# A change to a kernel

A Trainium2 kernel in raw Bass. Each change is traced through the code before it is run; then its result is given, and at the end why.

## The inputs

From the reference program:

~~~python
kernel_name = 'mk_xattn_ffn_d4_seqx_r8_2db85e'
~~~

The reference program's inputs, by name, type and shape:

~~~text
x: float32 [8, 256, 128]
ctx_1024: float32 [8, 512, 128]
fside_1x1xSxS2_0: float32 [1, 1, 256, 512]
mask_Bx1xSxS2_ik1: int32 [8, 1, 256, 512]
mask_BxS2_ik0: int32 [8, 512]
L0_xattn_Wq: float32 [128, 128]
L0_xattn_bq: float32 [128]
L0_xattn_Wk: float32 [128, 128]
L0_xattn_bk: float32 [128]
L0_xattn_Wv: float32 [128, 128]
L0_xattn_bv: float32 [128]
L0_xattn_Wo: float32 [128, 128]
L0_xattn_bo: float32 [128]
L0_ffn_gate_w: float32 [128, 8]
L0_ffn_w1: float32 [8, 128, 512]
L0_ffn_w2: float32 [8, 512, 128]
L1_xattn_Wq: float32 [128, 128]
L1_xattn_Wk: float32 [128, 128]
L1_xattn_Wv: float32 [128, 128]
L1_xattn_Wo: float32 [128, 128]
L1_ffn_ln_w: float32 [128]
L1_ffn_Wg: float32 [128, 8]
L1_ffn_bg: float32 [8]
L1_ffn_W1a: float32 [8, 128, 512]
L1_ffn_b1a: float32 [8, 512]
L1_ffn_W1b: float32 [8, 128, 512]
L1_ffn_b1b: float32 [8, 512]
L1_ffn_W2: float32 [8, 512, 128]
L1_ffn_b2: float32 [8, 128]
L2_xattn_ln_gamma: float32 [128]
L2_xattn_ln_beta: float32 [128]
L2_xattn_w_q: float32 [128, 1024]
L2_xattn_w_kv: float32 [128, 2048]
L2_xattn_w_out: float32 [1024, 128]
L2_xattn_b_out: float32 [128]
L2_xattn_gate: float32 [1]
L2_ffn_gate_w: float32 [128, 8]
L2_ffn_gate_b: float32 [8]
L2_ffn_w1: float32 [8, 128, 512]
L2_ffn_b1: float32 [8, 512]
L2_ffn_w2: float32 [8, 512, 128]
L2_ffn_b2: float32 [8, 128]
L3_xattn_wq: float32 [128, 16, 8]
L3_xattn_wk: float32 [128, 16, 8]
L3_xattn_wv: float32 [128, 16, 8]
L3_xattn_wo: float32 [16, 8, 128]
L3_ffn_W_base: float32 [128, 128]
L3_ffn_b_base: float32 [128]
L3_ffn_W_enc: float32 [8, 128, 32]
L3_ffn_b_enc: float32 [8, 32]
L3_ffn_W_dec: float32 [8, 32, 128]
L3_ffn_b_dec: float32 [8, 128]
L3_ffn_W_down: float32 [8, 128, 64]
L3_ffn_b_down: float32 [8, 64]
L3_ffn_W_up: float32 [8, 64, 128]
L3_ffn_b_up: float32 [8, 128]
L3_ffn_connected_idx: int32 [8]
~~~

## The kernel

This version passes the check below. Parts that the changes do not touch are left out, as marked.

~~~python
from contextlib import ExitStack
import numpy as np
import concourse.bass as bass
from concourse import mybir
F32 = mybir.dt.float32
BF16 = mybir.dt.bfloat16
I32 = mybir.dt.int32
ALU = mybir.AluOpType
ACT = mybir.ActivationFunctionType
AX = mybir.AxisListType
P = 128
B, S, D = 8, 256, 128
S2 = 512
QC, KC = S // P, S2 // P
TILES = B * QC
TOK = B * S
KTOK = B * S2
# ... lines 18 to 20 left out
def wait(eng, sem, value):
    if isinstance(value, int) and value <= 0:
        return
    eng.wait_ge(sem, value)
class Phase:
    def __init__(self, nc, name):
        self.nc, self.name, self.stack, self.sems = nc, name, ExitStack(), []
    def sb(self, name, shape, dt=F32):
        return self.stack.enter_context(self.nc.sbuf_tensor(f"{self.name}_{name}", shape, dt))
# ... lines 30 to 42 left out
        self.eng, self.sem, self.n = eng, sem, 0
# ... lines 44 to 51 left out
HEADS = 16
# ... lines 53 to 60 left out
def setup_phase(nc, core, dram):
    ph = Phase(nc, "setup")
    ctx = ph.sb("ctx", [P, KTOK // P, D])
    x_in, ctx_in, made, cleared, tr, cp, filled, rows_in = (ph.sem(n) for n in (
# ... lines 65 to 135 left out
def looped(eng, count, body):
    body(0)
    with eng.Fori(1, count) as it:
        body(it)
def project_phase(nc, core, dram, layer, held):
    ph = Phase(nc, f"proj{layer}")
# ... lines 142 to 341 left out
            dve.sem_inc(s["normed"], 1)
# ... lines 343 to 375 left out
UNIT = 8
UNITS = B * HEADS // UNIT
RING = 4
GROUP = 4
LAST = UNITS + 3
def core_phase(nc, core, dram, layer, held):
    ph = Phase(nc, f"core{layer}")
# ... lines 383 to 386 left out
    pT = [ph.sb(f"pT{g}", [P, GROUP, KC, S]) for g in range(2)]
# ... lines 388 to 391 left out
    mT = [ph.sb(f"mT{u}", [3 * UNIT, S], BF16) for u in range(2)]
    uT = [ph.sb(f"uT{g}", [P, S]) for g in range(2)]
    rec = ph.sb("rec", [P, QC, HEADS])
# ... lines 395 to 404 left out
    A, Bk, C, Dk, M = core.ps[0:2], core.ps[2:4], core.ps[4], core.ps[5:7], core.ps[7]
    SH, NO = 7, 3
    def steps(eng, step):
        for n in range(RING):
            step(n, n, 0)
        with eng.Fori(1, UNITS // RING) as it:
            for n in range(RING):
                step(it * RING + n, n, it)
        for n in range(UNITS, LAST):
            step(n, n % RING, n // RING)
    def has(n, lag):
        return not isinstance(n, int) or 0 <= n - lag < UNITS
    with nc.Block() as block:
        @block.sync
        def _(sp):
            sp.wait_ge(s["zeroed"], 2 * RING)
            def load(n, r, q):
                hf = r % 2
                b = q * 2 + r // 2
                wait(sp, s["pv"], q * (2 * RING) + (2 * r - 2 * (RING - 1)))
                h = slice(hf * UNIT, hf * UNIT + UNIT)
                sp.dma_start(ks[r][0:USED, :, :], core.kd[:, h, bass.ds(b * S2, S2)]).then_inc(s[f"in{r}"], 16)
                sp.dma_start(qs[r][0:USED, :, :], core.qd[:, h, bass.ds(b * S, S)]).then_inc(s[f"in{r}"], 16)
                sp.dma_start(vs[r][:, :, :, :], core.vd[bass.ds(b, 1), :, :, h, :].rearrange("o p k h d -> (o p) k h d")
                             ).then_inc(s[f"in{r}"], 16)
                if masked and hf == 0:
                    sp.dma_start(mrow[r // 2][:, :, :], core.mrd[bass.ds(b, 1)].rearrange("o p q k -> (o p) q k")
                                 ).then_inc(s[f"mrow_in{r // 2}"], 16)
                if masked and hf == 1:
                    sp.dma_start(mcol[r // 2][:, :, :], core.mcd[bass.ds(b, 1)].rearrange("o p k q -> (o p) k q")
                                 ).then_inc(s[f"mcol_in{r // 2}"], 16)
            def step(n, r, it):
                if not isinstance(n, int) or RING - 1 <= n < UNITS - 1:
                    load(n + 1, (r + 1) % RING, it + 1 if r == RING - 1 else it)
                if has(n, 1):
                    u, r1 = (r - 1) % 2, (r - 1) % RING
                    sp.wait_ge(s["m_cp"], n)
                    for i in range(3):
                        sp.dma_start(qs[r1][SHIFT_ROW + i:SHIFT_ROW + i + 1, :, :], mT[u][i * UNIT:i * UNIT + UNIT, :]
                                     ).then_inc(s[f"shift_in{r1}"], 16)
# ... lines 445 to 459 left out
        def _(pe):
            def step(n, r, it):
                r2, r3 = (r - 2) % RING, (r - 3) % RING
                q2 = it - (1 if r < 2 else 0)
                for j in range(UNIT):
# ... lines 465 to 471 left out
                    if has(n, 2):
# ... lines 473 to 476 left out
                        for hf in range(2):
                            wait(pe, s["exped"], n * 16 + (2 * j + hf - 1 - 32))
                            for k in range(2):
                                kc, o = 2 * hf + k, Bk[hf][:, k * S:k * S + S]
# ... lines 481 to 495 left out
                    if j in (1, 5):
                        lag, g, rr = (3, 1, r3) if j == 1 else (2, 0, r2)
                        if has(n, lag):
# ... lines 499 to 501 left out
                            for k in range(KC):
                                for i in range(GROUP):
                                    ins = pe.matmul(C[32 * i:32 * i + DH + 1, 0:S], vs[rr][:, k, g * GROUP + i, :],
                                                    pT[g][:, i, k, :], start=(k == 0), stop=(k == KC - 1),
                                                    skip_group_check=True)
# ... lines 507 to 518 left out
                    if r % 2 == 0 and has(n, 3):
                        bt = it * 2 + (r - 4) // 2
# ... lines 521 to 534 left out
        def _(act):
            def step(n, r, it):
                for j in range(UNIT):
                    if has(n, 2):
                        g = j // GROUP
                        if j % GROUP == 0:
                            wait(act, s["pv"], n * 2 + (g + 1 - 6))
                        for hf in range(2):
                            act.wait_ge(s["s2"], n * 16 + (2 * j + hf + 1 - 32))
                            act.activation(pT[g][:, j % GROUP, 2 * hf:2 * hf + 2, :],
                                           Bk[hf][:, :].rearrange("p (k q) -> p k q", k=2), ACT.Exp).then_inc(s["exped"], 1)
                    if j == 3 and has(n, 1):
                        u = (r - 1) % 2
                        act.wait_ge(s["m_tr"], n)
                        r3 = (r - 3) % RING
                        wait(act, s[f"shift_in{r3}"], it * 48 + (48 if r == 3 else 0))
                        act.activation(mT[u][:, :], M[0:3 * UNIT, 0:S], ACT.Copy).then_inc(s["m_cp"], 1)
                    if j in (1, 5):
                        lag, g = (3, 1) if j == 1 else (2, 0)
                        if has(n, lag):
                            G = n * 2 + (g - 2 * lag)
                            act.wait_ge(s["pv"], G + 1)
                            wait(act, s["u_tr"], G - 1)
                            act.activation(uT[g][:, :], C[:, 0:S], ACT.Copy).then_inc(s["u_cp"], 1)
                    if j == 5 and r % 2 == 0 and has(n, 3):
                        bt = it * 2 + (r - 4) // 2
                        act.wait_ge(s["a_tr"], bt + 1)
                        act.activation(attT[:, :], M[:, 0:S], ACT.Copy).then_inc(s["a_cp"], 1)
            steps(act, step)
        @block.vector
        def _(dve):
# ... lines 566 to 579 left out
                dve.sem_inc(s["m3_ready"], 1)
            def step(n, r, it):
                for j in range(UNIT):
                    if has(n, 0):
                        u = r % 2
                        if masked and j == 0 and u == 0:
                            dve.wait_ge(s[f"mrow_in{r // 2}"], it * 16 + 16)
                        for q in range(QC):
                            dve.wait_ge(s["s1"], n * 16 + (2 * j + q + 1))
                            if masked or biased:
                                dve.sem_inc(s["seen"], 1)
                            if masked or biased:
                                other = mrow[r // 2][:, q, :] if masked else held.frow[:, q, :]
                                dve.tensor_tensor_reduce(junk[:, q, :], A[q][:, :], other, 1.0, -3.4e38, ALU.add, ALU.max,
                                                         mx[u][:, q, j:j + 1]).then_inc(s["maxed"], 1)
                            else:
                                dve.tensor_reduce(mx[u][:, q, j:j + 1], A[q][:, :], AX.X, ALU.max).then_inc(s["maxed"], 1)
                    if j == 3 and r % 2 == 0 and has(n, 3):
                        bt = it * 2 + (r - 4) // 2
                        dve.wait_ge(s["u_tr"], bt * 4 + 4)
                        wait(dve, s["a_tr"], bt)
                        for q in range(QC):
                            d = Dk[q][:, :].rearrange("p (h c) -> p h c", c=32)
                            dve.reciprocal(rec[:, q, :], d[:, :, DH:DH + 1].rearrange("p h c -> p (h c)")
                                           ).then_inc(s["norm_ch"], 1)
                        dve.wait_ge(s["norm_ch"], bt * 2 + 2)
                        for q in range(QC):
                            d = Dk[q][:, :].rearrange("p (h c) -> p h c", c=32)
                            ins = dve.tensor_tensor(att[:, q, :].rearrange("p (h c) -> p h c", h=HEADS), d[:, :, 0:DH],
                                                    bc_last(rec[:, q, :], DH), ALU.mult)
                        ins.then_inc(s["normed"], 1)
                    if j == 7 and r % 2 == 0 and has(n, 3):
                        bt = it * 2 + (r - 4) // 2
                        dve.wait_ge(s["wo"], bt + 1)
                        xb = core.xs[:, bass.ds(bt * QC, QC), :]
                        dve.tensor_tensor(xb, M[:, 0:S].rearrange("p (q d) -> p q d", q=QC), xb, ALU.add).then_inc(s["added"], 1)
                if has(n, 0):
                    shift(n, r % 2, it)
# ... lines 618 to 620 left out
    held = Core()
    with ExitStack() as ctx:
        held.wo = ctx.enter_context(nc.sbuf_tensor(f"wo{layer}", [P, D], F32))
# ... lines 624 to 628 left out
EXPERTS = 8
# ... lines 630 to 636 left out
def gate_phase(nc, core, dram, layer, held):
    ph = Phase(nc, f"gate{layer}")
# ... lines 639 to 645 left out
    tot, rec = ph.sb("tot", [P, TILES]), ph.sb("rec", [P, TILES])
# ... lines 647 to 658 left out
    with nc.Block() as block:
        @block.sync
        def _(sp):
            sp.dma_start(gw[:, :], dram[g_name]).then_inc(s["w_in"], 16)
            if layer:
                sp.dma_start(gb[:, :], rows(dram[b_name])).then_inc(s["w_in"], 16)
                sp.dma_start(b2[:, :], dram[f"L{layer}_ffn_b2"]).then_inc(s["w_in"], 16)
            if layer == 1:
                sp.dma_start(lnw[:, :], rows(dram["L1_ffn_ln_w"])).then_inc(s["w_in"], 16)
# ... lines 668 to 670 left out
        def _(pool):
            pool.memset(tri[:, :, :], 1.0).then_inc(s["made"], 1)
            pool.wait_ge(s["made"], 1)
            pool.affine_select(out=tri[:, :, :], in_=tri[:, :, :], compare_op=ALU.is_ge, fill=0.0, base=-1,
                               pattern=[[1, EXPERTS], [-1, EXPERTS]], channel_multiplier=0).then_inc(s["made"], 1)
# ... lines 676 to 679 left out
        def _(pe):
# ... lines 681 to 685 left out
            pe.wait_ge(s["normed"], 1)
            for t in range(4):
                wait(pe, s["xT_cp"], t - 1)
                for k in range(4):
                    ins = pe.transpose(core.ps[4 + t % 2][:, k * P:k * P + P], core.xn[:, 4 * t + k, :], core.ident[:, :])
                ins.then_inc(s["xT"], 1)
            pe.wait_ge(s["xT_cp"], 4)
            pe.wait_ge(s["w_in"], 16 * w_count)
# ... lines 694 to 697 left out
            if layer:
                pe.wait_ge(s["weighed"], 1)
                for t in range(4):
                    wait(pe, s["wT_cp"], t - 1)
                    for k in range(4):
                        ins = pe.transpose(core.ps[4 + t % 2][0:EXPERTS, k * P:k * P + P], held.we[:, 4 * t + k, :], core.ident[:, :])
                    ins.then_inc(s["wT"], 1)
                for t in range(4):
                    pe.wait_ge(s["wT_cp"], t + 1)
# ... lines 707 to 712 left out
        def _(act):
# ... lines 714 to 717 left out
            for t in range(4):
                act.wait_ge(s["xT"], t + 1)
                act.activation(core.xnT[:, t * 512:t * 512 + 512], core.ps[4 + t % 2][:, :], ACT.Copy).then_inc(s["xT_cp"], 1)
            act.wait_ge(s["shifted"], 1)
            act.activation(pr[:, :, :], lg[:, :, :], ACT.Exp).then_inc(s["exped"], 1)
            if layer:
                for t in range(4):
                    act.wait_ge(s["wT"], t + 1)
                    act.activation(weT[:, t * 512:t * 512 + 512], core.ps[4 + t % 2][0:EXPERTS, :], ACT.Copy
                                   ).then_inc(s["wT_cp"], 1)
        @block.vector
        def _(dve):
            chain = Chain(dve, s["ch"])
            layer_norm(dve, s["pw_go"], s["pw_done"], chain, core, (xc, sq, st), 0)
            if layer == 1:
                dve.wait_ge(s["w_in"], 16 * w_count)
                chain(dve.tensor_tensor(sq[:, :, :], core.xn[:, :, :], core.xn[:, :, :], ALU.mult))
                chain(dve.tensor_reduce(st[:, 2, :], sq[:, :, :], AX.X, ALU.add))
                dve.tensor_scalar(st[:, 3, :], st[:, 2, :], 1.0 / D, float(np.finfo(np.float32).eps), ALU.mult, ALU.add
                                  ).then_inc(s["pw_go"], 1)
                dve.wait_ge(s["pw_done"], 2)
                chain(dve.tensor_tensor(xc[:, :, :], core.xn[:, :, :], bc_last(st[:, 4, :], D), ALU.mult))
                chain(dve.tensor_tensor(core.xn[:, :, :], xc[:, :, :], over_tiles(lnw[:, :]), ALU.mult))
            dve.sem_inc(s["normed"], 1)
            dve.wait_ge(s["logits"], 1)
            dve.wait_ge(s["w_in"], 16 * w_count)
# ... lines 744 to 749 left out
            if layer:
# ... lines 751 to 754 left out
                dve.wait_ge(s["made"], 2)
# ... lines 756 to 761 left out
            dve.wait_ge(s["exped"], 1)
# ... lines 763 to 769 left out
            if layer:
                for t in range(4):
                    dve.wait_ge(s["b2_mm"], t + 1)
                    xb = core.xs[:, 4 * t:4 * t + 4, :]
# ... lines 774 to 776 left out
def experts_phase(nc, core, dram, layer, held):
    ph = Phase(nc, f"experts{layer}")
# ... lines 779 to 791 left out
    with nc.Block() as block:
        @block.sync
        def _(sp):
            for e in range(EXPERTS):
                for i, n in enumerate(in_names):
                    sp.dma_start(w1[i][:, e, :], dram[n][e]).then_inc(s[f"w_in{e}"], 16)
                sp.dma_start(w2[:, e, :, :], dram[out_name][e].rearrange("(c p) d -> p c d", p=P)).then_inc(s[f"w_in{e}"], 16)
        @block.tensor
        def _(pe):
            def turn(tb):
                for e in range(EXPERTS + 1):
                    if e < EXPERTS:
                        pe.wait_ge(s[f"w_in{e}"], 16 * n_w)
# ... lines 805 to 811 left out
                    if e > 0:
                        i = tb * EXPERTS + (e - 1)
                        wait(pe, s["added"], i * 4 - 4)
# ... lines 815 to 840 left out
        def _(dve):
            def add(tb, e):
                dve.wait_ge(s["down"], tb * (EXPERTS * 4) + (e * 4 + 4))
                wait(dve, s["added"], tb * (EXPERTS * 4) + e * 4)
                for t in range(4):
                    xt = core.xs[:, bass.ds(tb * 4 + t, 1), :].rearrange("p o d -> p (o d)")
                    w = held.we[:, bass.ds(tb * 4 + t, 1), e:e + 1].rearrange("p o e -> p (o e)")
                    dve.scalar_tensor_tensor(out=xt, in0=outs[e % 2][:, t * P:t * P + P], scalar=w, in1=xt,
                                             op0=ALU.mult, op1=ALU.add).then_inc(s["added"], 1)
            def turn(tb):
                for e in range(EXPERTS):
                    if gated:
                        for f in range(FC):
# ... lines 854 to 856 left out
                            dve.scalar_tensor_tensor(out=h[e % 2][:, f, :], in0=banks[(f * UP + 1) % 4][:, :],
                                                     scalar=held.b1[1][:, e * FC + f:e * FC + f + 1],
                                                     in1=act_a[f % 2][:, :], op0=ALU.add, op1=ALU.mult).then_inc(s["h_ready"], 1)
# ... lines 860 to 865 left out
    held = Core()
    with ExitStack() as ctx:
        held.we = ctx.enter_context(nc.sbuf_tensor(f"we{layer}", [P, TILES, EXPERTS], F32))
        held.b1 = [ctx.enter_context(nc.sbuf_tensor(f"b1_{layer}{i}", [P, EXPERTS * FC], F32)) for i in range(2)]
# ... lines 870 to 873 left out
def choose_phase(nc, core, dram, held):
    ph = Phase(nc, "choose0")
# ... lines 876 to 881 left out
    R = B * EXPERTS
# ... lines 883 to 914 left out
def routed_phase(nc, core, dram, held):
    ph = Phase(nc, "routed0")
# ... lines 917 to 927 left out
    with nc.Block() as block:
        @block.sync
        def _(sp):
            for e in range(EXPERTS):
                sp.dma_start(w1[:, e, :], dram["L0_ffn_w1"][e]).then_inc(s[f"w_in{e}"], 16)
                sp.dma_start(w2[:, e, :, :], dram["L0_ffn_w2"][e].rearrange("(c p) d -> p c d", p=P)).then_inc(s[f"w_in{e}"], 16)
        @block.gpsimd
        def _(pool):
            pool.iota(iota_i[:, :], pattern=[[1, CAP]], base=0, channel_multiplier=0).then_inc(s["made"], 1)
        @block.vector
        def _(dve):
            dve.wait_ge(s["made"], 1)
            dve.tensor_copy(iota[:, :], iota_i[:, :]).then_inc(s["made"], 1)
            dve.wait_ge(s["made"], 2)
# ... lines 942 to 957 left out
            for b in range(B):
                dve.wait_ge(s["sum"], b + 1)
                xb = core.xs[:, QC * b:QC * b + QC, :]
                dve.tensor_tensor(xb, core.ps[6 + b % 2][:, 0:S].rearrange("p (q d) -> p q d", q=QC), xb, ALU.add
                                  ).then_inc(s["added"], 1)
        @block.tensor
        def _(pe):
# ... lines 965 to 978 left out
            for p in range(PAIRS):
                for j in range(2):
                    e = 2 * p + j
                    pe.wait_ge(s[f"w_in{e}"], 32)
# ... lines 983 to 999 left out
            for b in range(B):
                wait(pe, s["added"], b - 1)
# ... lines 1002 to 1007 left out
        def _(act):
            for b in range(B):
# ... lines 1010 to 1012 left out
                for q in range(QC):
                    i = b * QC + q
                    act.wait_ge(s["back_tr"], i + 1)
                    act.activation(back[:, b, :, q * P:q * P + P], core.ps[2 + i % 2][:, :].rearrange("p (e t) -> p e t", e=PAIRS),
                                   ACT.Copy).then_inc(s["back_cp"], 1)
# ... lines 1018 to 1025 left out
    held = Core()
    with ExitStack() as ctx:
        held.we = ctx.enter_context(nc.sbuf_tensor("we0", [P, TILES, EXPERTS], F32))
        held.slot = ctx.enter_context(nc.sbuf_tensor("slot0", [P, QC, B * EXPERTS], F32))
        held.b1 = []
# ... lines 1031 to 1035 left out
def adapters_phase(nc, core, dram):
    ph = Phase(nc, "adapt3")
# ... lines 1038 to 1052 left out
    before = ph.sb("before", [P, B, AD])
    same = ph.sb("same", [P, AD, AD])
# ... lines 1055 to 1061 left out
    with nc.Block() as block:
        @block.sync
        def _(sp):
            def load(dst, src, sem="w_in"):
                sp.dma_start(dst, src).then_inc(s[sem], 16)
# ... lines 1067 to 1078 left out
        def _(pool):
            pool.iota(iota_i[:, :], pattern=[[1, AD]], base=0, channel_multiplier=0).then_inc(s["made"], 1)
            pool.memset(tri[:, :, :], 1.0).then_inc(s["made"], 1)
            pool.memset(ad[:, :, :], 1.0).then_inc(s["made"], 1)
            pool.wait_ge(s["made"], 3)
            pool.affine_select(out=tri[:, :, :], in_=tri[:, :, :], compare_op=ALU.is_ge, fill=0.0, base=-1,
                               pattern=[[1, AD], [-1, AD]], channel_multiplier=0).then_inc(s["made"], 1)
            power(pool, core, st, s["pw_go"], s["pw_done"], 0)
        @block.tensor
        def _(pe):
            pe.wait_ge(s["vec_in"], 48)
            pe.transpose(core.ps[7][:, 0:NV], vec_rows[:, :], core.ident[0:NV, 0:NV]).then_inc(s["vecT"], 1)
            pe.wait_ge(s["normed"], 1)
            for t in range(4):
                wait(pe, s["xT_cp"], t - 1)
                for k in range(4):
                    ins = pe.transpose(core.ps[4 + t % 2][:, k * P:k * P + P], core.xn[:, 4 * t + k, :], core.ident[:, :])
                ins.then_inc(s["xT"], 1)
            pe.wait_ge(s["xT_cp"], 4)
            pe.wait_ge(s["w_in"], 16 * 8)
# ... lines 1099 to 1111 left out
            pe.matmul(core.ps[6][:, 0:B * AD], core.ones[:, :], part[:, :, :], start=True, stop=True).then_inc(s["loss_mm"], 1)
# ... lines 1113 to 1124 left out
            for b in range(B):
                wait(pe, s["added"], b - 1)
                for q in range(QC):
                    o, t = core.ps[2 + b % 2][:, q * P:q * P + P], slice((b * QC + q) * P, (b * QC + q + 1) * P)
                    pe.matmul(o, core.xnT[:, t], wbase[:, :], start=True, stop=False)
# ... lines 1130 to 1134 left out
        def _(act):
            act.wait_ge(s["vecT"], 1)
            act.activation(vec[:, :], core.ps[7][:, 0:NV], ACT.Copy).then_inc(s["vec_cp"], 1)
            for t in range(4):
                act.wait_ge(s["xT"], t + 1)
                act.activation(core.xnT[:, t * 512:t * 512 + 512], core.ps[4 + t % 2][:, :], ACT.Copy).then_inc(s["xT_cp"], 1)
# ... lines 1141 to 1154 left out
            for k in range(2):
                act.activation(adT[:, 4 * k:4 * k + 4, :], core.ps[4 + k][0:AD + 1, :].rearrange("p (b t) -> p b t", b=4), ACT.Copy
                               ).then_inc(s["adT_cp"], 1)
            act.wait_ge(s["masks"], 2)
            for tb in range(TB):
                for c in range(4):
                    act.wait_ge(s["down"], tb * 4 + c + 1)
                    for k in range(2):
                        b = 2 * tb + k
                        act.activation(mid[c][:, b * S:b * S + S], core.ps[c % 2][:, k * S:k * S + S], ACT.Relu,
                                       bias=mbias[:, c, b:b + 1], scale=mask[:, c, b:b + 1]).then_inc(s["mid"], 1)
        @block.vector
        def _(dve):
            chain = Chain(dve, s["ch"])
            layer_norm(dve, s["pw_go"], s["pw_done"], chain, core, (xc, sq, st), 0)
            dve.sem_inc(s["normed"], 1)
            dve.wait_ge(s["xT_cp"], 4)
            dve.wait_ge(s["vec_cp"], 1)
            for tb in range(TB):
                for n in range(AD):
# ... lines 1175 to 1177 left out
                    dve.scalar_tensor_tensor(out=diff[n % 2][:, :], in0=core.ps[2 + n % 2][:, :], scalar=vec[:, 2 + n:3 + n],
                                             in1=core.xnT[:, tb * 512:tb * 512 + 512], op0=ALU.add, op1=ALU.subtract
                                             ).then_inc(s["diff"], 1)
            dve.wait_ge(s["w_in"], 16 * 8)
            dve.wait_ge(s["made"], 4)
            chain(dve.tensor_copy(cidx[:, :], cidx_i[:, :]))
            chain(dve.tensor_copy(iota[:, :], iota_i[:, :]))
            chain(dve.tensor_tensor(same[:, :, :], bc_last(iota[:, :], AD), over_tiles(cidx[:, :], AD), ALU.is_equal))
            dve.wait_ge(s["loss_mm"], 1)
            chain(dve.tensor_copy(loss[:, :, :], core.ps[6][:, 0:B * AD].rearrange("p (b n) -> p b n", b=B)))
            chain(dve.tensor_reduce(least[:, :], loss[:, :, :], AX.X, ALU.min))
            chain(dve.tensor_tensor(loss[:, :, :], loss[:, :, :], bc_last(least[:, :], AD), ALU.is_equal))
            four = [P, B, AD, AD]
            chain(dve.tensor_tensor(cube[:, :, :, :], loss[:, :, :].rearrange("p b (o n) -> p b o n", o=1).to_broadcast(four),
                                    tri[:, :, :].rearrange("p (b n) m -> p b n m", b=1).to_broadcast(four), ALU.mult))
            chain(dve.tensor_reduce(before[:, :, :], cube[:, :, :, :], AX.X, ALU.add))
            chain(dve.tensor_scalar(before[:, :, :], before[:, :, :], 0.0, None, ALU.is_equal))
            chain(dve.tensor_tensor(loss[:, :, :], loss[:, :, :], before[:, :, :], ALU.mult))
            chain(dve.tensor_tensor(cube[:, :, :, :], loss[:, :, :].rearrange("p b (o n) -> p b o n", o=1).to_broadcast(four),
                                    same[:, :, :].rearrange("p (b m) n -> p b m n", b=1).to_broadcast(four), ALU.mult))
            chain(dve.tensor_reduce(ad[:, :, 0:AD].rearrange("p b m -> p b m"), cube[:, :, :, :], AX.X, ALU.add))
            dve.sem_inc(s["chosen"], 1)
            for half in range(2):
                p = slice(64 * half, 64 * half + 64)
                chain(dve.tensor_copy(mask[p, :, :], ad[p, :, 0:AD].rearrange("p b (c m) -> p m c b", m=2)[:, half, :, :]))
            dve.sem_inc(s["masks"], 1)
            dve.tensor_tensor(mbias[:, :, :], mask[:, :, :], bc_last(vec[:, 2 + AD:NV], B), ALU.mult).then_inc(s["masks"], 1)
            for b in range(B):
                dve.wait_ge(s["out"], b + 1)
                xb = core.xs[:, QC * b:QC * b + QC, :]
                dve.tensor_tensor(xb, core.ps[2 + b % 2][:, 0:S].rearrange("p (q d) -> p q d", q=QC), xb, ALU.add
                                  ).then_inc(s["added"], 1)
    ph.close()
DW = 64
INNER = HEADS * DW
HP = HEADS // 2
def wide_norm_phase(nc, core, dram, held):
    ph = Phase(nc, "wnorm")
# ... lines 1216 to 1240 stand in the diff
                for k in range(4):
                    ins = pe.transpose(core.ps[4 + t % 2][:, k * P:k * P + P], core.xn[:, 4 * t + k, :], core.ident[:, :])
# ... lines 1243 to 1248 stand in the diff
                act.wait_ge(s["xT"], t + 1)
                act.activation(core.xnT[:, t * 512:t * 512 + 512], core.ps[4 + t % 2][:, :], ACT.Copy).then_inc(s["xT_cp"], 1)
        @block.vector
        def _(dve):
            chain = Chain(dve, s["ch"])
            layer_norm(dve, s["pw_go"], s["pw_done"], chain, core, (xc, sq, st), 0)
            layer_norm(dve, s["pw_go"], s["pw_done"], chain, core, (xc, sq, st), 1)
            dve.wait_ge(s["w_in"], 64)
            chain(dve.tensor_tensor(xc[:, :, :], core.xn[:, :, :], over_tiles(gamma[:, :]), ALU.mult))
            chain(dve.tensor_tensor(core.xn[:, :, :], xc[:, :, :], over_tiles(beta[:, :]), ALU.add))
            dve.sem_inc(s["normed"], 1)
            dve.wait_ge(s["tanh"], 1)
            chain(dve.tensor_scalar(bo[:, :], bo[:, :], held.tanh[:, 0:1], None, ALU.mult))
            chain(dve.tensor_tensor(core.xs[:, :, :], core.xs[:, :, :], over_tiles(bo[:, :]), ALU.add))
# ... lines 1263 to 1276 stand in the diff
    m3 = ph.sb("m3", [P, QC, 2, 3])
    mT = [ph.sb(f"mT{r}", [P, S], BF16) for r in range(R2)]
# ... lines 1279 to 1311 stand in the diff
            pool.affine_select(out=pick[:, :, :], in_=pick[:, :, :], compare_op=ALU.is_ge, fill=0.0, base=0,
                               pattern=[[-3, 2], [0, P]], channel_multiplier=1).then_inc(s["picked"], 1)
# ... lines 1314 to 1347 stand in the diff
                    pe.wait_ge(s["exped"], n * 4 - 8)
                    pe.wait_ge(s["v_cp"], n - 2)
                    wait(pe, s["normed"], n - 3)
# ... lines 1351 to 1373 stand in the diff
                        pe.wait_ge(s["m3_ready"], n)
                        wait(pe, s["q_cp"], n + 1 if has(n, 0) else N)
# ... lines 1376 to 1405 stand in the diff
                                           Bk[half][:, :].rearrange("p (c q) -> p c q", c=2), ACT.Exp).then_inc(s["exped"], 1)
                    if h == 0 and has(n, 1):
                        act.wait_ge(s["m_tr"], n)
                        wait(act, s["s2"], n * 4 - 8)
                        act.activation(mT[(k - 1) % R2][0:6, :], J[1][0:6, 0:S], ACT.Copy).then_inc(s["m_cp"], 1)
# ... lines 1411 to 1425 stand in the diff
                if has(n, 1):
                    for h in range(2):
# ... lines 1428 to 1437 stand in the diff
                    wait(dve, s["m_tr"], n - 1)
                    def link(ins, i):
                        ins.then_inc(s["shift_ch"], 1)
                        dve.wait_ge(s["shift_ch"], n * SH + (i - SH))
                    link(dve.tensor_scalar(mneg[:, :, :], m, -1.0, None, ALU.mult), 1)
                    link(dve.tensor_copy(mp[0][:, :, :], mneg[:, :, :]), 2)
                    link(dve.tensor_copy(m3[:, :, :, 0], mp[0][:, :, :]), 3)
                    link(dve.tensor_tensor(mrest[:, :, :], mneg[:, :, :], mp[0][:, :, :], ALU.subtract), 4)
                    link(dve.tensor_copy(mp[1][:, :, :], mrest[:, :, :]), 5)
# ... lines 1447 to 1469 stand in the diff
        wide_norm_phase(nc, core, dram, held)
        wide_core_phase(nc, core, dram, held)
SUBLAYERS = ("attn0", "ffn0", "attn1", "ffn1", "attn2", "ffn2", "attn3", "ffn3")
def build(nc, dram, out, phases=SUBLAYERS):
    core = Core()
    with ExitStack() as ctx:
        def sb(name, shape, dt=F32):
            return ctx.enter_context(nc.sbuf_tensor(name, shape, dt))
        core.xs, core.xn = sb("xs", [P, TILES, D]), sb("xn", [P, TILES, D])
        core.ctxT, core.xnT = sb("ctxT", [P, KTOK]), sb("xnT", [P, TOK])
        core.ident, core.identb = sb("ident", [P, P]), sb("identb", [P, P], BF16)
        core.half = sb("half", [P, TILES])
        core.ones = sb("ones", [P, P])
        core.ps = [ctx.enter_context(nc.psum_tensor(f"ps{i}", [P, 512], F32)) for i in range(8)]
        core.kd = nc.dram_tensor("k_rows", [USED, HEADS, KTOK], BF16, kind="Internal").ap()
        core.qd = nc.dram_tensor("q_rows", [USED, HEADS, TOK], BF16, kind="Internal").ap()
        core.vd = nc.dram_tensor("v_rows", [B, P, KC, HEADS, DH + 1], F32, kind="Internal").ap()
        core.mrd = nc.dram_tensor("mask_rows", [B, P, QC, S2], BF16, kind="Internal").ap()
        core.mcd = nc.dram_tensor("mask_cols", [B, P, KC, S], BF16, kind="Internal").ap()
        setup_phase(nc, core, dram)
        for ph in phases:
            if ph == "attn2":
                wide_attention(nc, core, dram)
            elif ph.startswith("attn"):
                attention(nc, core, dram, int(ph[4:]))
            elif ph in ("ffn1", "ffn2"):
                top2_ffn(nc, core, dram, int(ph[3:]))
            elif ph == "ffn0":
                routed_ffn(nc, core, dram)
            elif ph == "ffn3":
                adapters_phase(nc, core, dram)
        done = ctx.enter_context(nc.semaphore("stored"))
        with nc.Block() as block:
            @block.sync
            def _(sp):
                sp.dma_start(out.rearrange("b (q p) d -> p (b q) d", p=P), core.xs[:, :, :]).then_inc(done, 16)
# ... lines 1506 to 1512 left out
    arrays, dram = {}, {}
# ... lines 1514 to 1516 left out
        dram[name] = nc.dram_tensor(f"in_{name}", a.shape, _mybir.dt.from_np(a.dtype), kind="ExternalInput").ap()
# ... lines 1518 to 1521 left out
~~~

## The check

Each version is built for the chip and then run in the instruction-level simulator with its race detector on. The run must end, and the outputs must be finite and agree with the reference within bounds. A version can fail by a data race, a semaphore race, a deadlock, NaN or inf, wrong values, a read of memory that it has not written, or a refusal by the build. The simulator fills memory that was never written with NaN and refuses most reads of bytes that still belong to an earlier tile. The race detector takes semaphore waits and drains, with what follows from them, as order. Queue order serves between TensorE's matmuls and transposes, except in the row-tile case below; on another engine it does not order a compute instruction's write after an earlier compute instruction's read, whatever the distance. It also counts as data races, when nothing orders them, two engines on one PSUM bank and 32-partition quadrant, reads included; two matmuls from different row tiles of one tiling mode into one bank and quadrant; and two Pool instructions in which different Q7 cores both read or both write the same 16 partitions, the cores being counted from each operand's start partition. A wait on an engine's compute instruction covers its earlier compute instructions. Most reads of SBUF or PSUM bytes last written under another tensor's name are refused, padding included.

## Change 1, to the kernel above

~~~diff
--- before.py
+++ after.py
@@ -1216,25 +1216,44 @@
     xc, sq, st = ph.sb("xc", [P, TILES, D]), ph.sb("sq", [P, TILES, D]), ph.sb("st", [P, 5, TILES])
     gamma, beta, bo = ph.sb("gamma", [P, D]), ph.sb("beta", [P, D]), ph.sb("bo", [P, D])
     gate = ph.sb("gate", [P, 1])
-    names = ["w_in", "big_in", "ch", "pw_go", "pw_done", "normed", "xT", "xT_cp", "tanh"]
+    wq = ph.sb("wq", [P, INNER])
+    wT = ph.sb("wT", [P, 2, HP, P])
+    names = ["w_in", "big_in", "out_in", "ch", "pw_go", "pw_done", "normed", "xT", "xT_cp", "tanh", "wT_mm", "wT_cp", "wm_mm", "wm_cp"]
     s = {n: ph.sem(n) for n in names}
     with nc.Block() as block:
         @block.sync
         def _(sp):
+            sp.dma_start(wq[:, :], dram["L2_xattn_w_q"]).then_inc(s["big_in"], 16)
+            sp.dma_start(held.wkv[:, :], dram["L2_xattn_w_kv"]).then_inc(s["big_in"], 16)
             sp.dma_start(gamma[:, :], rows(dram["L2_xattn_ln_gamma"])).then_inc(s["w_in"], 16)
             sp.dma_start(beta[:, :], rows(dram["L2_xattn_ln_beta"])).then_inc(s["w_in"], 16)
             sp.dma_start(bo[:, :], rows(dram["L2_xattn_b_out"])).then_inc(s["w_in"], 16)
             sp.dma_start(gate[:, :], rows(dram["L2_xattn_gate"])).then_inc(s["w_in"], 16)
-            sp.dma_start(held.wq[:, :], dram["L2_xattn_w_q"]).then_inc(s["big_in"], 16)
-            sp.dma_start(held.wkv[:, :], dram["L2_xattn_w_kv"]).then_inc(s["big_in"], 16)
-            sp.dma_start(held.wout[:, :, :], dram["L2_xattn_w_out"].rearrange("(c p) d -> p c d", p=P)).then_inc(s["big_in"], 16)
-            sp.wait_ge(s["big_in"], 48)
+            sp.dma_start(held.wout[:, :, :], dram["L2_xattn_w_out"].rearrange("(c p) d -> p c d", p=P)).then_inc(s["out_in"], 16)
+            sp.wait_ge(s["out_in"], 16)
         @block.gpsimd
         def _(pool):
             power(pool, core, st, s["pw_go"], s["pw_done"], 0)
             power(pool, core, st, s["pw_go"], s["pw_done"], 1)
         @block.tensor
         def _(pe):
+            pe.wait_ge(s["big_in"], 32)
+            for t in range(2 * HP // 4):
+                wait(pe, s["wT_cp"], t - 1)
+                for k in range(4):
+                    w, p = divmod(4 * t + k, HP)
+                    ins = pe.transpose(core.ps[t % 2][:, k * P:k * P + P], (wq, held.wkv)[w][:, p * P:p * P + P], core.ident[:, :])
+                ins.then_inc(s["wT_mm"], 1)
+            pe.wait_ge(s["wT_cp"], 2 * HP // 4)
+            for t in range(HP // 4):
+                wait(pe, s["wm_cp"], 2 * t)
+                for k in range(4):
+                    for h in range(2):
+                        d = slice(DW * h, DW * h + DW)
+                        ins = pe.matmul(core.ps[2 + h][:, k * P:k * P + P], wT[d, 0, 4 * t + k, :], wT[d, 1, 4 * t + k, :],
+                                        start=True, stop=True)
+                        if k == 3:
+                            ins.then_inc(s["wm_mm"], 1)
             pe.wait_ge(s["normed"], 1)
             for t in range(4):
                 wait(pe, s["xT_cp"], t - 1)
@@ -1243,6 +1262,15 @@
                 ins.then_inc(s["xT"], 1)
         @block.scalar
         def _(act):
+            act.activation(held.ctx16[:, :], core.ctxT[:, :], ACT.Copy)
+            for t in range(2 * HP // 4):
+                act.wait_ge(s["wT_mm"], t + 1)
+                act.activation(wT[:, :, :, :].rearrange("p w n d -> p (w n d)")[:, t * 512:t * 512 + 512], core.ps[t % 2][:, :],
+                               ACT.Copy).then_inc(s["wT_cp"], 1)
+            for t in range(2 * HP // 4):
+                act.wait_ge(s["wm_mm"], t + 1)
+                act.activation(held.wm[:, 8 * (t // 2) + t % 2:8 * (t // 2) + 8:2, :], core.ps[2 + t % 2][:, :].rearrange("p (h d) -> p h d", h=4),
+                               ACT.Copy, scale=DW ** -0.5).then_inc(s["wm_cp"], 1)
             act.wait_ge(s["w_in"], 64)
             act.activation(held.tanh[:, :], gate[:, :], ACT.Tanh).then_inc(s["tanh"], 1)
             for t in range(4):
@@ -1263,14 +1291,14 @@
     ph.close()
 def wide_core_phase(nc, core, dram, held):
     ph = Phase(nc, "wide")
-    R, R2 = 4, 2
-    ctxb = ph.sb("ctxb", [P, S2])
-    k32 = [ph.sb(f"k32_{r}", [P, S2]) for r in range(R)]
-    k16 = [ph.sb(f"k16_{r}", [P, S2], BF16) for r in range(R2)]
+    R, R2, TURN = 4, 2, 2 * HP
+    ctxb = [ph.sb(f"ctxb{u}", [P, S2]) for u in range(2)]
     q32 = [ph.sb(f"q32_{r}", [P, 2, S]) for r in range(R)]
     q16 = [ph.sb(f"q16_{r}", [P, 2, S], BF16) for r in range(R2)]
     v = [ph.sb(f"v{r}", [P, KC, P]) for r in range(R)]
     pT = [ph.sb(f"pT{r}", [P, 2, KC, S]) for r in range(R2)]
+    half_sum = ph.sb("half_sum", [P, 2, KC // 2, S])
+    key_sum = [ph.sb(f"key_sum{r}", [P, 2, S]) for r in range(R2)]
     mx = [ph.sb(f"mx{r}", [P, QC, 2]) for r in range(R2)]
     mneg, mrest = ph.sb("mneg", [P, QC, 2]), ph.sb("mrest", [P, QC, 2])
     mp = [ph.sb(f"mp{i}", [P, QC, 2], BF16) for i in range(2)]
@@ -1279,33 +1307,36 @@
     pick = ph.sb("pick", [P, 2, P], BF16)
     rec = ph.sb("rec", [P, S])
     un = [ph.sb(f"un{r}", [P, S]) for r in range(R2)]
-    names = ["made", "picked", "ctx_in", "k_mm", "k_cp", "q_mm", "q_cp", "q16_cp", "v_mm", "v_cp", "s1", "maxed", "shift_ch",
-             "m3_ready", "m_tr", "m_cp", "s2", "exped", "pv", "rec", "normed", "o_mm", "added"]
+    names = ["made", "picked", "ctx_in0", "ctx_in1", "q_mm", "q_cp", "q16_cp", "v_mm", "v_cp", "s1", "maxed", "shift_ch",
+             "m3_ready", "m_tr", "m_cp", "s2", "exped", "halved", "summed", "pv", "sum_mm", "rec", "normed", "o_mm", "added"]
     s = {n: ph.sem(n) for n in names}
     A, Bk, J, C, O = core.ps[0:2], core.ps[2:4], core.ps[4:6], core.ps[6], core.ps[7]
     N = B * HP
     SH = 7
-    SCALE = DW ** -0.5
     def steps(eng, step):
-        for k in range(HP):
+        for k in range(TURN):
             step(k, k, 0)
-        with eng.Fori(1, B) as it:
-            for k in range(HP):
-                step(it * HP + k, k, it)
-        for k in range(3):
-            step(N + k, k, B)
+        with eng.Fori(1, N // TURN) as it:
+            for k in range(TURN):
+                step(it * TURN + k, k, it)
+        for k in range(4):
+            step(N + k, k, N // TURN)
     def has(n, lag):
         return not isinstance(n, int) or 0 <= n - lag < N
     with nc.Block() as block:
         @block.sync
         def _(sp):
-            def load(b):
-                wait(sp, s["v_mm"], b * HP)
-                sp.dma_start(ctxb[:, :], core.ctxT[:, bass.ds(b * S2, S2)]).then_inc(s["ctx_in"], 16)
-            looped(sp, B, load)
+            def load(it):
+                for u in range(2):
+                    wait(sp, s["s2"], it * (TURN * 4) + (u * HP - HP) * 4)
+                    sp.dma_start(ctxb[u][:, :], core.ctxT[:, bass.ds(it * (2 * S2) + u * S2, S2)]).then_inc(s[f"ctx_in{u}"], 16)
+            for u in range(2):
+                sp.dma_start(ctxb[u][:, :], core.ctxT[:, u * S2:u * S2 + S2]).then_inc(s[f"ctx_in{u}"], 16)
+            with sp.Fori(1, B // 2) as it:
+                load(it)
         @block.gpsimd
         def _(pool):
-            for t in q32 + mT:
+            for t in mT:
                 pool.memset(t[:], 0.0).then_inc(s["made"], 1)
             pool.memset(pick[:, :, :], 1.0).then_inc(s["picked"], 1)
             pool.wait_ge(s["picked"], 1)
@@ -1314,34 +1345,45 @@
             pool.wait_ge(s["picked"], 2)
             pool.affine_select(out=pick[:, :, :], in_=pick[:, :, :], compare_op=ALU.is_gt, fill=0.0, base=3,
                                pattern=[[3, 2], [0, P]], channel_multiplier=-1).then_inc(s["picked"], 1)
+            def step(n, k, it):
+                if has(n, 3):
+                    p = pT[(k - 3) % R2]
+                    pool.wait_ge(s["exped"], n * 4 - 8)
+                    pool.tensor_tensor(half_sum[:, :, :, :], p[:, :, 0:KC // 2, :], p[:, :, KC // 2:KC, :], ALU.add
+                                       ).then_inc(s["halved"], 1)
+                    pool.wait_ge(s["halved"], n - 2)
+                    wait(pool, s["sum_mm"], n - 4)
+                    pool.tensor_tensor(key_sum[(k - 3) % R2][:, :, :], half_sum[:, :, 0, :], half_sum[:, :, 1, :], ALU.add
+                                       ).then_inc(s["summed"], 1)
+            steps(pool, step)
         @block.tensor
         def _(pe):
-            pe.wait_ge(s["made"], R + R2)
+            pe.wait_ge(s["made"], R2)
             pe.wait_ge(s["picked"], 3)
             def step(n, k, it):
-                pair, r, r2 = k, k % R, k % R2
+                pair, bu = k % HP, k // HP
                 if has(n, 0):
-                    wait(pe, s["v_cp"], n)
-                    pe.matmul(J[0][:, :], held.wkv[:, pair * P:pair * P + P], core.ctxT[:, bass.ds(it * S2, S2)],
-                              start=True, stop=True).then_inc(s["k_mm"], 1)
                     wait(pe, s["m_cp"], n - 1)
-                    pe.matmul(J[1][:, 0:S], held.wq[:, pair * P:pair * P + P], core.xnT[:, bass.ds(it * S, S)],
-                              start=True, stop=True).then_inc(s["q_mm"], 1)
+                    wait(pe, s["q16_cp"], n)
+                    for h in range(2):
+                        ins = pe.matmul(J[1][:, h * S:h * S + S], held.wm[:, 2 * pair + h, :],
+                                        core.xnT[:, bass.ds(it * (2 * S) + bu * S, S)], start=True, stop=True)
+                    ins.then_inc(s["q_mm"], 1)
                 if has(n, 1):
-                    m = n - 1
-                    pe.wait_ge(s["k_cp"], n)
                     pe.wait_ge(s["q16_cp"], n)
+                    kb = (k - 1) // HP
                     for h in range(2):
                         for q in range(QC):
                             wait(pe, s["maxed"], n * 4 + (2 * h + q - 1 - 4))
-                            pe.matmul(A[q][:, :], q16[(k - 1) % R2][:, h, q * P:q * P + P], k16[(k - 1) % R2][:, :],
+                            pe.matmul(A[q][:, :], q16[(k - 1) % R2][:, h, q * P:q * P + P],
+                                      held.ctx16[:, bass.ds(it * (2 * S2) + kb * S2, S2)],
                                       start=True, stop=True).then_inc(s["s1"], 1)
                 if has(n, 0):
-                    pe.wait_ge(s["k_cp"], n + 1)
-                    if k == 0:
-                        pe.wait_ge(s["ctx_in"], it * 16 + 16)
+                    wait(pe, s["v_cp"], n)
+                    if pair == 0:
+                        pe.wait_ge(s[f"ctx_in{bu}"], it * 16 + 16)
                     for c in range(KC):
-                        ins = pe.matmul(J[0][:, c * P:c * P + P], ctxb[:, c * P:c * P + P],
+                        ins = pe.matmul(J[0][:, c * P:c * P + P], ctxb[bu][:, c * P:c * P + P],
                                         held.wkv[:, INNER + pair * P:INNER + pair * P + P], start=True, stop=True)
                     ins.then_inc(s["v_mm"], 1)
                 if has(n, 3):
@@ -1351,23 +1393,19 @@
                     r3 = (k - 3) % R
                     for c in range(KC):
                         for h in range(2):
-                            pe.matmul(C[64 * h:64 * h + DW, 0:S], v[r3][:, c, h * DW:h * DW + DW], pT[r3 % R2][:, h, c, :],
-                                      start=(c == 0), stop=(c == KC - 1), skip_group_check=True)
-                    for c in range(KC):
-                        for h in range(2):
-                            ins = pe.matmul(C[64 * h:64 * h + DW, S:2 * S], core.ones[:, 0:DW], pT[r3 % R2][:, h, c, :],
+                            ins = pe.matmul(C[64 * h:64 * h + DW, 0:S], v[r3][:, c, h * DW:h * DW + DW], pT[r3 % R2][:, h, c, :],
                                             start=(c == 0), stop=(c == KC - 1), skip_group_check=True)
                     ins.then_inc(s["pv"], 1)
                 for h in range(2):
                     if has(n, 2):
                         if h == 0:
                             pe.wait_ge(s["m_cp"], n - 1)
-                        r3 = (k - 2) % R
+                        r3, cb = (k - 2) % R, (k - 2) // HP % 2
                         for half in range(2):
                             wait(pe, s["exped"], n * 4 + (2 * h + half - 1 - 8))
                             for c in range(2):
                                 kc, o = 2 * half + c, Bk[half][:, c * S:c * S + S]
-                                pe.matmul(o, k32[r3][:, kc * P:kc * P + P], q32[r3][:, h, :], start=True, stop=False)
+                                pe.matmul(o, ctxb[cb][:, kc * P:kc * P + P], q32[r3][:, h, :], start=True, stop=False)
                                 ins = pe.matmul(o, pick[:, h, :], mT[r3 % R2][:, :], start=False, stop=True)
                             ins.then_inc(s["s2"], 1)
                     if h == 0 and has(n, 1):
@@ -1376,30 +1414,36 @@
                         for q in range(QC):
                             ins = pe.transpose(J[1][0:6, q * P:q * P + P], m3[:, q, :, :], core.ident[:, :])
                         ins.then_inc(s["m_tr"], 1)
-                if has(n, 3):
-                    p3 = (k - 3) % HP
-                    pe.wait_ge(s["normed"], n - 2)
-                    if p3 == 0:
-                        wait(pe, s["added"], it)
+                    if h == 0 and has(n, 3):
+                        pe.wait_ge(s["summed"], n - 2)
+                        for hh in range(2):
+                            ins = pe.matmul(C[64 * hh:64 * hh + DW, S:2 * S], core.ones[:, 0:DW], key_sum[(k - 3) % R2][:, hh, :],
+                                            start=True, stop=True, skip_group_check=True)
+                        ins.then_inc(s["sum_mm"], 1)
+                if has(n, 4):
+                    p4 = (k - 4) % HP
+                    pe.wait_ge(s["normed"], n - 3)
+                    if p4 == 0:
+                        wait(pe, s["added"], it * 2 + (k - 4) // HP)
                     for q in range(QC):
-                        ins = pe.matmul(O[:, q * P:q * P + P], un[(k - 3) % R2][:, q * P:q * P + P], held.wout[:, p3, :],
-                                        start=(p3 == 0 and q == 0), stop=(p3 == HP - 1), skip_group_check=True)
+                        ins = pe.matmul(O[:, q * P:q * P + P], un[(k - 4) % R2][:, q * P:q * P + P], held.wout[:, p4, :],
+                                        start=(p4 == 0 and q == 0), stop=(p4 == HP - 1), skip_group_check=True)
                     ins.then_inc(s["o_mm"], 1)
             steps(pe, step)
         @block.scalar
         def _(act):
-            act.wait_ge(s["made"], R + R2)
+            act.wait_ge(s["made"], R2)
             def step(n, k, it):
                 if has(n, 0):
-                    act.wait_ge(s["k_mm"], n + 1)
+                    act.wait_ge(s["q_mm"], n + 1)
                     wait(act, s["s2"], n * 4 - 12)
-                    act.activation(k32[k % R][:, :], J[0][:, :], ACT.Copy)
-                    wait(act, s["s1"], n * 4 - 4)
-                    act.activation(k16[k % R2][:, :], J[0][:, :], ACT.Copy).then_inc(s["k_cp"], 1)
+                    act.activation(q32[k % R][:, :, :], J[1][:, :].rearrange("p (h q) -> p h q", h=2), ACT.Copy
+                                   ).then_inc(s["q_cp"], 1)
                 for h in range(2):
                     if has(n, 2):
                         if h == 0:
                             wait(act, s["pv"], n - 3)
+                            wait(act, s["halved"], n - 3)
                         for half in range(2):
                             act.wait_ge(s["s2"], n * 4 + (2 * h + half + 1 - 8))
                             act.activation(pT[k % R2][:, h, 2 * half:2 * half + 2, :],
@@ -1411,15 +1455,8 @@
             steps(act, step)
         @block.vector
         def _(dve):
-            dve.wait_ge(s["made"], R + R2)
             def step(n, k, it):
                 if has(n, 0):
-                    dve.wait_ge(s["q_mm"], n + 1)
-                    wait(dve, s["s2"], n * 4 - 12)
-                    for h in range(2):
-                        p = slice(64 * h, 64 * h + 64)
-                        ins = dve.tensor_scalar(q32[k % R][p, h, :], J[1][p, 0:S], SCALE, None, ALU.mult)
-                    ins.then_inc(s["q_cp"], 1)
                     wait(dve, s["s1"], n * 4 - 4)
                     dve.wait_ge(s["q_cp"], n + 1)
                     dve.tensor_copy(q16[k % R2][:, :, :], q32[k % R][:, :, :]).then_inc(s["q16_cp"], 1)
@@ -1428,10 +1465,6 @@
                         for q in range(QC):
                             dve.wait_ge(s["s1"], n * 4 + (2 * h + q + 1 - 4))
                             dve.tensor_reduce(mx[(k - 1) % R2][:, q, h:h + 1], A[q][:, :], AX.X, ALU.max).then_inc(s["maxed"], 1)
-                if has(n, 0):
-                    dve.wait_ge(s["v_mm"], n + 1)
-                    wait(dve, s["pv"], n - 3)
-                    dve.tensor_copy(v[k % R][:, :, :], J[0][:, :].rearrange("p (c d) -> p c d", c=KC)).then_inc(s["v_cp"], 1)
                 if has(n, 1):
                     m = mx[(k - 1) % R2][:, :, :]
                     dve.wait_ge(s["maxed"], n * 4)
@@ -1447,23 +1480,29 @@
                     link(dve.tensor_copy(m3[:, :, :, 1], mp[1][:, :, :]), 6)
                     link(dve.tensor_tensor(m3[:, :, :, 2], mrest[:, :, :], mp[1][:, :, :], ALU.subtract), 7)
                     dve.sem_inc(s["m3_ready"], 1)
+                if has(n, 0):
+                    dve.wait_ge(s["v_mm"], n + 1)
+                    wait(dve, s["pv"], n - 3)
+                    dve.tensor_copy(v[k % R][:, :, :], J[0][:, :].rearrange("p (c d) -> p c d", c=KC)).then_inc(s["v_cp"], 1)
                 if has(n, 3):
-                    dve.wait_ge(s["pv"], n - 2)
+                    dve.wait_ge(s["sum_mm"], n - 2)
                     dve.reciprocal(rec[:, :], C[:, S:2 * S]).then_inc(s["rec"], 1)
                     dve.wait_ge(s["rec"], n - 2)
                     wait(dve, s["o_mm"], n - 4)
                     dve.tensor_tensor(un[(k - 3) % R2][:, :], C[:, 0:S], rec[:, :], ALU.mult).then_inc(s["normed"], 1)
-                    if (k - 3) % HP == HP - 1:
-                        dve.wait_ge(s["o_mm"], it * HP)
-                        xb = core.xs[:, bass.ds(it * QC - QC, QC), :]
-                        dve.scalar_tensor_tensor(out=xb, in0=O[:, 0:S].rearrange("p (q d) -> p q d", q=QC),
-                                                 scalar=held.tanh[:, 0:1], in1=xb, op0=ALU.mult, op1=ALU.add).then_inc(s["added"], 1)
+                if has(n, 4) and (k - 4) % HP == HP - 1:
+                    dve.wait_ge(s["o_mm"], n - 3)
+                    bt = it * (2 * QC) + (k - 4) // HP * QC
+                    xb = core.xs[:, bass.ds(bt, QC), :]
+                    dve.scalar_tensor_tensor(out=xb, in0=O[:, 0:S].rearrange("p (q d) -> p q d", q=QC),
+                                             scalar=held.tanh[:, 0:1], in1=xb, op0=ALU.mult, op1=ALU.add).then_inc(s["added"], 1)
             steps(dve, step)
     ph.close()
 def wide_attention(nc, core, dram):
     held = Core()
     with ExitStack() as ctx:
-        held.wq = ctx.enter_context(nc.sbuf_tensor("wq2", [P, INNER], F32))
+        held.wm = ctx.enter_context(nc.sbuf_tensor("wm2", [P, 2 * HP, P], F32))
+        held.ctx16 = ctx.enter_context(nc.sbuf_tensor("ctx16", [P, KTOK], BF16))
         held.wkv = ctx.enter_context(nc.sbuf_tensor("wkv2", [P, 2 * INNER], F32))
         held.wout = ctx.enter_context(nc.sbuf_tensor("wout2", [P, HP, D], F32))
         held.tanh = ctx.enter_context(nc.sbuf_tensor("tanh2", [P, 1], F32))
~~~

### Trace

1. The diff, hunk by hunk.
 - wnorm: adds `wq` and `wT`, and the semaphores `out_in`, `wT_mm`, `wT_cp`, `wm_mm`, `wm_cp`. PE transposes into `ps[0:2]` and forms per-head products in `ps[2:4]`. ACT fills `held.ctx16`, `wT` and `held.wm`.
 - wide, tiles: two `ctxb`; `k32` and `k16` go; `half_sum` and `key_sum` come; turns of 16 steps with a tail of 4.
 - SP: double-buffered loads. Pool: key sums over `pT`.
 - PE: q from `held.wm`, s1 from `ctx16`, s2 from `ctxb`, the denominator from `key_sum`, output lag 4.
 - ACT: q copy into `q32`, `halved` wait. DVE: q scaling removed, v copy moved, `added` at lag 4.
 - held: `wm` and `ctx16` replace `wq`.

2. Weight product. HP = 8, so there are 4 transpose groups; t=2 waits `wT_cp` 1 before reusing `ps[0]`. Group t lands at flat columns 512t, that is w = t//2, and the matmul's `wT[d, 0, pair, :]` and `wT[d, 1, pair, :]` name the q and k blocks. PE reads `wq` and `held.wkv` after `big_in` 32, the sum of both DMAs. The output has q-model rows and context columns, so q' = Wk Wqᵀ x. The factor 64^-0.5 sits in the ACT copy.

3. Do the row tiles collide? h=0 uses partitions 0–63 and h=1 uses 64–127, but they write `ps[2]` and `ps[3]`, different banks. `wm_mm` becomes 1 at k=3, h=0 and 2 at h=1. The Trainium skill says matmuls start and complete in program order, packed tiles included, so `wm_mm >= 1` means `ps[2]` is complete. Group t=1 waits `wm_cp` 2, after both banks are read. The copies write heads 0,2,4,6, then 1,3,5,7, then 8,10,12,14 and 9,11,13,15: all 16.

4. `ctx16` carries no increment. Its PE readers are in the next phase, and ACT's later `wm_cp` and `xT_cp` increments follow it on the same engine; PE waits on `wm_cp` 2 in this phase, which covers the earlier instruction. The first write is therefore under its own name and ordered. Space: the wide phase gains `half_sum` 4 KiB, `key_sum` 4 KiB and 2 KiB of context, and loses 8 KiB of `k32` and 2 KiB of `k16`; held grows 12 KiB. Printed totals stay near 41 + 28 + 50 KiB, far below 208.

5. Context buffers. For it=1, SP waits `s2` 32 for u=0, which is pairs 0–7 complete, and 64 for u=1. V matmuls of those pairs precede their s2 on PE. PE waits `ctx_in0` 32 at n=16; `s2` 32 comes at step 9, so no cycle. `ctx_in1` 32 is needed at n=24 and `s2` 64 comes at step 17. `cb` at k=0,1 is 1, at k=2..9 it is 0, at k=10 it is 1. At k=0 `kb` is -1, giving it*1024 - 512, the previous batch; in the tail that is 3584.

6. Bank `J[1]`. At step n, PE waits `m_cp` n-1 (mT copy for n-2 read) and `q16_cp` n, which DVE raised after `q_cp` n. The m transposes wait `q_cp` n+1, so ACT's q read has ended; the mT copy is covered by the next step's `m_cp`. `J[0]` now holds v only, guarded by `v_cp` n.

7. `q32` slots. ACT overwrites index n-4 after `s2` 4n-12, the four s2 groups of n-4. Is DVE's read of that slot also ordered? `q_mm` n+1 follows PE's `q16_cp` n. That line orders it. The zero fill went away together with the `made` wait on DVE; q32 is now fully written by ACT, and DVE touches no memset tile.

8. Pool `half_sum`. The next step's first add overwrites bytes that the second add reads; Pool queue order does not serve for this. Does anything else? The first add at step n+1 waits `exped` 4n-4. The last of those exponentials, index n-2, needs its s2 with h=1 at PE step n, issued after PE's `pe.wait_ge(s["summed"], n - 2)`, which is the second add of step n. First trip: step 4 needs `exped` 8, hence step 3's h=1, hence `summed` 1. Last: step 66 needs `exped` 256, from step 65 after `summed` 63. So the chain orders write after read.

9. The other sum buffers. The second add waits `halved` n-2 for its input and `sum_mm` n-4, which retires `key_sum` of index n-5, the same slot. ACT rewrites `pT` of index n-4 after `pv` n-3 and `halved` n-3; both readers are covered. The GpSimd adds' operands are all SBUF fp32 from partition 0, so each Q7 core stays on its own partitions.

10. Bank `C`. pv of n-3 waits `normed` n-3, after DVE read the prior pair. sum_mm comes later on PE with `start=True`; it clears bits of finished pv groups and keeps their data. DVE waits `sum_mm` n-2, which covers pv. `rec` is rewritten only after that wait, and PE's pv of that step waited on the previous `normed`, so the earlier read of `rec` is ordered too.

11. Output. Index n-4 waits `normed` n-3. DVE rewrites `un` after `o_mm` n-4, which covers n-5, the slot's reader. `p4 == 0` at k=4 waits `added` 2*it, at k=12 2*it+1. DVE adds at k=3 (offset 4*it-2) and k=11 (4*it) after `o_mm` n-3; head k=3 is excluded by `has`. Tail k=3, it=4 gives 14, the last batch.

12. Cycles within step n: PE issues q, s1 and v, then pv needs `exped` 4n-8 and `normed` n-3 from step n-1. m_tr needs `m3_ready` n, which DVE raises before waiting on v_mm, sum_mm or o_mm. ACT's q copy needs only step-n q. sum needs Pool, whose exponentials are from step n-1. s2 h=1 then follows. No ring closes. v moved after the shift chain: `v_cp` n+1, which DVE raises at step n, is first needed at step n+1, so this holds.

13. DVE's shift tiles keep their link waits, and `m3` keeps `m_tr` n-1. Numerically, the bf16 maximum is only a softmax shift, present in numerator and denominator alike; the scores stay fp32.

14. No fault was found. The riskiest new access is Pool rewriting `half_sum`, ordered only through `summed`, the h=1 s2 and `exped`; `pe.wait_ge(s["summed"], n - 2)`, standing before h=1, closes it. A smaller doubt is `wm_mm` raised from two row tiles, settled by program-order completion. The forecast is a pass.

Verdict before the run: it passes the check (chance of passing: 86 in 100).

### Result

The version passed the check.

## Why change 1 passed

A near version failed with a data race:

~~~text
PsumBankConflict: PSUM bank conflict (core 0): PE WRITE(ps2) and the earlier PE WRITE(ps2) both use PSUM bank 2, partitions 0-31, and nothing orders them: the earlier instruction is PE instruction #4867 and engine PE is only synchronized with PE instructions through #4866. PSUM collision: two Tensor Engine matmuls from different row tiles (stationary operands at SBUF partitions 0 and 64, tiling mode 64x128) write the same PSUM bank quadrant (partitions 0-127 and 0-127) without ordering. The PE array runs different row tiles of one tiling mode concurrently; on trn2 this is NRT error 1004 (PSUM_COLLISION) at 4 or more fp32 columns per matmul and silently wrong sums at 1-2 columns.
[cut]
~~~

From that version to this one:

~~~diff
--- before.py
+++ after.py
@@ -1246,11 +1246,13 @@
                 ins.then_inc(s["wT_mm"], 1)
             pe.wait_ge(s["wT_cp"], 2 * HP // 4)
-            for t in range(2 * HP // 4):
-                wait(pe, s["wm_cp"], t - 1)
+            for t in range(HP // 4):
+                wait(pe, s["wm_cp"], 2 * t)
                 for k in range(4):
-                    p, h = divmod(4 * t + k, 2)
-                    d = slice(DW * h, DW * h + DW)
-                    ins = pe.matmul(core.ps[2 + t % 2][:, k * P:k * P + P], wT[d, 0, p, :], wT[d, 1, p, :], start=True, stop=True)
-                ins.then_inc(s["wm_mm"], 1)
+                    for h in range(2):
+                        d = slice(DW * h, DW * h + DW)
+                        ins = pe.matmul(core.ps[2 + h][:, k * P:k * P + P], wT[d, 0, 4 * t + k, :], wT[d, 1, 4 * t + k, :],
+                                        start=True, stop=True)
+                        if k == 3:
+                            ins.then_inc(s["wm_mm"], 1)
             pe.wait_ge(s["normed"], 1)
             for t in range(4):
@@ -1268,5 +1270,5 @@
             for t in range(2 * HP // 4):
                 act.wait_ge(s["wm_mm"], t + 1)
-                act.activation(held.wm[:, 4 * t:4 * t + 4, :], core.ps[2 + t % 2][:, :].rearrange("p (h d) -> p h d", h=4),
+                act.activation(held.wm[:, 8 * (t // 2) + t % 2:8 * (t // 2) + 8:2, :], core.ps[2 + t % 2][:, :].rearrange("p (h d) -> p h d", h=4),
                                ACT.Copy, scale=DW ** -0.5).then_inc(s["wm_cp"], 1)
             act.wait_ge(s["w_in"], 64)
~~~

The place where the near version broke is the per-head weight product in the norm phase. Heads h=0 and h=1 take their stationary operand from `wT[d, 0, 4 * t + k, :]` at partitions 0 and 64, so they are different row tiles, and their outputs span all 128 partitions. `core.ps[2 + h][:, k * P:k * P + P]` gives each row tile its own bank. Between groups, `wait(pe, s["wm_cp"], 2 * t)` holds t=1 until ACT has copied both banks.

The near version took `p, h = divmod(4 * t + k, 2)` and wrote `core.ps[2 + t % 2]`, so consecutive matmuls from partitions 0 and 64 entered one bank. Its message says so: two PE writes to `ps2`, tiling mode 64x128, stationary operands at partitions 0 and 64, unordered. Disjoint columns did not help.

The deciding rule, given by the message and by the Trainium skill's PSUM page, is that different row tiles of one tiling mode may not write one PSUM bank and quadrant without synchronization. ACT's strided destination `8 * (t // 2) + t % 2:8 * (t // 2) + 8:2` puts each bank's four heads back in order: 0,2,4,6 from `ps2`, then 1,3,5,7 from `ps3`.

The trace in hindsight. The forecast was right. Step 3 decided it: it asked whether the row tiles collide and closed that with the separate banks, `ps[2]` and `ps[3]`, and with `wm_cp` 2 before t=1.

Step 5's "in the tail that is 3584" holds on a recount: the tail has it = 64 // 16 = 4, so k=0 gives 4*1024 - 512 = 3584. Step 8's last trip also recounts: step 66 needs `exped` 4*66 - 8 = 256. 

Step 14's doubts, `half_sum` reuse and `wm_mm` raised from two row tiles, are settled for the checker by the pass; the chip was not run.

To carry over. When a matmul is split by head so that stationary operands start at different partitions, check that different row tiles of one tiling mode write different PSUM banks or quadrants, and that a wait or an explicit drain precedes another row tile's reuse of a bank and quadrant; disjoint columns are not enough.
